# A change to a kernel

A Trainium2 kernel in raw Bass. Each change is traced through the code before it is run; then its result is given, and at the end why.

## The inputs

From the reference program:

~~~python
kernel_name = 'mk_gps_d2_gnn_r8_1b6e70'
~~~

The reference program's inputs, by name, type and shape:

~~~text
x: float32 [2500, 256]
src: int32 [42500]
dst: int32 [42500]
edge_type_8: int32 [42500]
L0_gnn_basis: float32 [4, 256, 256]
L0_gnn_comp: float32 [8, 4]
L0_gnn_loop_weight: float32 [256, 256]
L0_gnn_bias_param: float32 [256]
L0_mix_Wqkv: float32 [768, 256]
L0_mix_bqkv: float32 [768]
L0_mix_Wproj: float32 [256, 256]
L0_mix_bproj: float32 [256]
L0_mix_temperature: float32 [1, 8, 1, 1]
L0_ffn_gate_w: float32 [256, 8]
L0_ffn_gate_b: float32 [8]
L0_ffn_W1: float32 [8, 256, 512]
L0_ffn_b1: float32 [8, 512]
L0_ffn_W2: float32 [8, 512, 256]
L0_ffn_b2: float32 [8, 256]
L1_gnn_W: float32 [8, 256, 64]
L1_gnn_a: float32 [8, 128]
L1_gnn_Wo: float32 [512, 256]
L1_gnn_bo: float32 [256]
L1_mix_Wq: float32 [256, 256]
L1_mix_Wkv: float32 [512, 256]
L1_mix_Wproj: float32 [256, 256]
L1_mix_bproj: float32 [256]
L1_ffn_Wr: float32 [256, 8]
L1_ffn_br: float32 [8]
L1_ffn_W1: float32 [8, 256, 256]
L1_ffn_b1: float32 [8, 256]
L1_ffn_g1: float32 [8, 256]
L1_ffn_be1: float32 [8, 256]
L1_ffn_m1: float32 [8, 256]
L1_ffn_v1: float32 [8, 256]
L1_ffn_W2: float32 [8, 256, 256]
L1_ffn_b2: float32 [8, 256]
L1_ffn_g2: float32 [8, 256]
L1_ffn_be2: float32 [8, 256]
L1_ffn_m2: float32 [8, 256]
L1_ffn_v2: float32 [8, 256]
L1_ffn_Wo: float32 [8, 256, 256]
L1_ffn_bo: float32 [8, 256]
~~~

## The kernel

This version passes the check below. Parts that the changes do not touch are left out, as marked.

~~~python
from contextlib import ExitStack, contextmanager
import concourse.bass as bass
from concourse import mybir
F32 = mybir.dt.float32
F16 = mybir.dt.float16
I32 = mybir.dt.int32
ALU = mybir.AluOpType
ACT = mybir.ActivationFunctionType
AX = mybir.AxisListType.X
ds = bass.ds
P = 128
N = 2500
T = -(-N // P)
NP = T * P
LAST = N - (T - 1) * P
D = 256
K = D // P
# ... lines 18 to 26 left out
H = 8
# ... lines 28 to 31 left out
NBATCH = -(-((E + T * (P - 1)) // P) // BATCH)
# ... lines 33 to 40 left out
WIDTH = [(SUP if NARROW_AT.index(s) % 2 else 1) if s in NARROW_AT else BATCH for s in range(NBATCH)]
CLASS_AT = {BATCH: 0, SUP: QUADS, 1: QUADS + PAIRED}
FIRST_COLUMN = [(CLASS_AT[w] + WIDTH[:s].count(w)) * BATCH for s, w in enumerate(WIDTH)]
# ... lines 44 to 54 left out
        self.eng, self.sem, self.base, self.k = eng, sem, 0, 0
    def inc(self, ins):
        ins.then_inc(self.sem, 1)
        self.k += 1
# ... lines 59 to 74 left out
def tensors(nc, ctx):
    def sb(name, shape, dt=F32):
        return ctx.enter_context(nc.sbuf_tensor(name, shape, dt))
    def ps(name, shape, dt=F32):
        return ctx.enter_context(nc.psum_tensor(name, shape, dt))
    sems = []
    def sem(name):
        sems.append(nc.alloc_semaphore(name))
        return sems[-1]
# ... lines 84 to 88 left out
def layernorm_stats(dve, link, st, stats, mean, var, taken=False):
# ... lines 90 to 99 left out
    link(dve.scalar_tensor_tensor(out=s[:, :, 3], in0=s[:, :, 0], scalar=0.25, in1=s[:, :, 0], op0=ALU.mult, op1=ALU.mult))
    link(dve.tensor_tensor(var[:, :], var[:, :], s[:, :, 3], ALU.add))
XR = 4
MARK = 49152.0
SPREAD = 32 + T
# ... lines 105 to 107 left out
TILES_AT = 5
SQ_AT = 12
PUTS = 4
# ... lines 111 to 113 left out
        sb, ps, sem = tensors(nc, ctx)
# ... lines 115 to 135 left out
        before = sb("before", [P, P], F16)
# ... lines 137 to 156 left out
        spread = sb("spread", [SPREAD, T, EP], F16)
# ... lines 158 to 168 left out
        mean = sb("mean", [P, T])
        sd = sb("sd", [P, T])
        rstd = sb("rstd", [P, T])
        xn = sb("xn", [P, 3, D])
        xT = sb("xT", [P, XR, D])
# ... lines 174 to 181 left out
        p_c = ps("p_c", [P, 512])
# ... lines 183 to 187 left out
        p_h = (p_lv[:, 0], p_lv[:, 1], p_qk[:, 0], p_qk[:, 1])
        x_cleared = sem("x_cleared")
        x_in = [sem(f"x_in{g}") for g in range(NG)]
        w_in = sem("w_in")
# ... lines 192 to 195 left out
        rstd_ready = sem("rstd_ready")
        centered = sem("centered")
        xn_ready = sem("xn_ready")
        transposed = sem("transposed")
        xT_ready = sem("xT_ready")
# ... lines 201 to 239 left out
        h_ready = sem("h_ready")
        h_copied = sem("h_copied")
# ... lines 242 to 391 left out
            def norm(lo, hi):
                s = stats[:, lo * 6:hi * 6].rearrange("p (t c) -> p t c", c=6)
                m, v = mean[:, lo:hi], sd[:, lo:hi]
                for t in range(lo, hi):
                    if t % GT == 0:
                        dve.wait_ge(x_in[t // GT], 16 if t // GT < NG - 1 else 32)
                    link.inc(dve.bn_stats(stats[:, t * 6:(t + 1) * 6], st.x[:, t * D:(t + 1) * D]))
                dve.wait_ge(dv, link.base + link.k)
                link.inc(dve.tensor_tensor(m, s[:, :, 1], s[:, :, 4], ALU.add))
                link.inc(dve.tensor_tensor(s[:, :, 0], s[:, :, 1], s[:, :, 4], ALU.subtract))
                link(dve.tensor_tensor(v, s[:, :, 2], s[:, :, 5], ALU.add))
                link.inc(dve.tensor_scalar(m, m, -0.5, None, ALU.mult))
                link.inc(dve.tensor_scalar(v, v, 1.0 / D, LN_EPS, ALU.mult, ALU.add))
                link(dve.scalar_tensor_tensor(out=s[:, :, 3], in0=s[:, :, 0], scalar=0.25, in1=s[:, :, 0], op0=ALU.mult, op1=ALU.mult))
                link(dve.tensor_tensor(v, v, s[:, :, 3], ALU.add))
                dve.sem_inc(var_ready, 1)
# ... lines 408 to 574 left out
            def deviation(lo, hi, n):
                act.wait_ge(var_ready, n)
                nc.scalar.activation(sd[:, lo:hi], sd[:, lo:hi], ACT.Sqrt).then_inc(sd_ready, 1)
# ... lines 578 to 632 left out
            def turn(t):
                pe.wait_ge(xn_ready, t + 1)
                if t >= 2:
                    pe.wait_ge(xT_ready, t - 1)
                for k in range(K):
                    last = pe.transpose(p_x[:, t % 2, k * P:(k + 1) * P], xn[:, t % 3, k * P:(k + 1) * P], st.ident[:, :])
                last.then_inc(transposed, 1)
# ... lines 640 to 750 left out
        sb, ps, sem = tensors(nc, ctx)
# ... lines 752 to 761 left out
        qT = sb("qT0", [P, 2, 2, 4 * P], BF16)
# ... lines 763 to 770 left out
        p_kv = ps("p_kv", [P, 512])
# ... lines 772 to 906 left out
            def key_features(n):
                dve.wait_ge(kx_ready, 2 * (n + 1))
                if n >= 3:
                    dve.wait_ge(kf_used, n - 2)
                dve.wait_ge(kn_ready, n + 1)
                pair = kx[:, n % 3].rearrange("p i t c -> p (i t) c")
                mate = p_kx[:, n % 2].rearrange("p i t c -> p (i t) c")
                b = mate.ap
                shifts = bass.AP(mate.tensor, mate.offset + 1, [b[0], [48, 4], [1, SHIFTS], [1, DH]])
                dve.tensor_tensor(kf[:, n % 3].rearrange("p i t (j e) -> p (i t) j e", e=DH),
                                  pair[:, :, 0:DH].unsqueeze(2).broadcast_to([P, 4, SHIFTS, DH]), shifts, ALU.mult).then_inc(kf_ready, 1)
                dve.tensor_tensor(pair[:, :, DH:DH + DH // 2], pair[:, :, 0:DH // 2], mate[:, :, 0:DH // 2],
                                  ALU.mult).then_inc(kf_ready, 1)
# ... lines 920 to 946 left out
            def query_features(q, c, i):
                n = CH * q + c
                dve.wait_ge(sel_ready, 12 * q + 2 + 2 * c + i + 1)
                dve.wait_ge(a_ready, 2 * q + i + 1)
                if n >= 3:
                    dve.wait_ge(y_done, n - 2)
                dve.tensor_tensor(fT[:, n % 3, i], a_sb[:, q % 2, i], p_sel[:, i], ALU.mult).then_inc(f_ready, 1)
# ... lines 954 to 1036 left out
            def take_kv(p):
                act.wait_ge(kf_used, HG * (p + 1))
                if p:
                    act.wait_ge(kvs_ready, 3 * p)
                for i in range(2):
                    r = slice(64 * i, 64 * i + DH + 1)
                    nc.scalar.copy(kvT[r, 0:FQ], p_kv[r, :]).then_inc(kvT_ready, 1)
                    nc.scalar.copy(kvT[r, FQ:], p_y[r, 0:FL]).then_inc(kvT_ready, 1)
# ... lines 1045 to 1050 left out
            def take_q(q):
                act.wait_ge(q_turned, q + 1)
                nc.scalar.copy(qT[0:3 * DH, q % 2], p_qT[0:3 * DH]).then_inc(qT_ready, 1)
# ... lines 1054 to 1205 left out
HS = HID0 // P
BT = 4
NBLK = T // BT
NCH = 2 * T
NBM = (2 * NP + NE * (P - 1)) // P
SETS = ((0, 4), (4, 8), (8, 12), (12, 16), (16, 18), (18, 20))
# ... lines 1212 to 1217 left out
        sb, ps, sem = tensors(nc, ctx)
# ... lines 1219 to 1221 left out
        mean = sb("mean_m", [P, T])
        sd = sb("sd_m", [P, T])
        rstd = sb("rstd_m", [P, T])
        xn = sb("xn_m", [P, T * D])
        xT = sb("xT_m", [P, 2, 2 * D])
        p_t = ps("p_t0", [P, 2, 512])
# ... lines 1228 to 1238 left out
        xn_ready = sem("xn_ready0")
        xn_kept = sem("xn_kept0")
        x_turned = sem("x_turned0")
        xT_ready = sem("xT_ready0")
# ... lines 1243 to 1254 left out
            def measure(t):
                dve.wait_ge(o_used, t + 1)
                link.inc(dve.bn_stats(st.stats[:, t * 6:(t + 1) * 6], st.x[:, t * D:(t + 1) * D]))
# ... lines 1258 to 1270 left out
            def invert(n):
                lo, hi = SETS[n]
                dve.wait_ge(sd_ready, n + 1)
                link(dve.reciprocal(rstd[:, lo:hi], sd[:, lo:hi]))
            def norm(t):
                dve.tensor_scalar(xn[:, t * D:(t + 1) * D], st.x[:, t * D:(t + 1) * D], mean[:, t:t + 1], rstd[:, t:t + 1],
                                  ALU.subtract, ALU.mult).then_inc(xn_ready, 1)
# ... lines 1278 to 1314 left out
            def deviation(n):
                lo, hi = SETS[n]
                act.wait_ge(var_ready, n + 1)
                nc.scalar.activation(sd[:, lo:hi], sd[:, lo:hi], ACT.Sqrt).then_inc(sd_ready, 1)
            def take_x(q):
                act.wait_ge(x_turned, q + 1)
                if q > 1:
                    act.wait_ge(gated, 2 * (q - 1))
                nc.scalar.copy(xT[:, q % 2], p_x[:, q % 2]).then_inc(xT_ready, 1)
# ... lines 1324 to 1346 left out
            def turn(t):
                pe.wait_ge(a_ready, t + 1)
                if t >= 2:
                    pe.wait_ge(aT_ready, t - 1)
                for k in range(K):
                    last = pe.transpose(p_t[:, t % 2, k * P:(k + 1) * P], a[:, t % 3, k * P:(k + 1) * P], st.ident[:, :])
                last.then_inc(transposed, 1)
# ... lines 1354 to 1395 left out
        sb, ps, sem = tensors(nc, ctx)
# ... lines 1397 to 1405 left out
        ones = sb("ones_m", [P, P])
# ... lines 1407 to 1423 left out
        hi = sb("hi_m", [P, NCH], F16)
        lo = sb("lo_m", [P, NCH], F16)
        lo_hot = sb("lo_hot_m", [P, NCH // CP, P, CP], F16)
        hi_val = sb("hi_val_m", [P, NCH // CP, NBM, CP], F16)
        after = sb("after_m", [1, NBM, NE])
# ... lines 1429 to 1549 left out
HF = H * HID1
def moe0(nc, io, st):
    RX = 6
    RY = 4
    with ExitStack() as ctx:
        sb, ps, sem = tensors(nc, ctx)
        xg = sb("xg", [P, RX, D])
        xT = sb("xT_g", [P, 2, D])
# ... lines 1558 to 1563 left out
        p_h = ps("p_hg", [P, 2, 512])
# ... lines 1565 to 1567 left out
        xT_ready = sem("xT_ready_g")
        h_ready = sem("h_ready_g")
# ... lines 1570 to 1627 left out
        def _(act):
            def take_x(k):
                act.wait_ge(x_turned, k + 1)
                if k > 1:
                    act.wait_ge(h_ready, k - 1)
                nc.scalar.copy(xT[:, k % 2], p_x[:, k % 2, 0:D]).then_inc(xT_ready, 1)
            def gelu(k):
# ... lines 1635 to 1638 left out
                for s in range(HS):
                    last = nc.scalar.activation(hT[:, k % 2, s * P:(s + 1) * P], p_h[:, k % 2, s * P:(s + 1) * P], ACT.Gelu,
                                                bias=st.b1_all[:, ds(e * HS + s, 1)])
# ... lines 1642 to 1649 left out
        def _(pe):
# ... lines 1651 to 1657 left out
            def first(k):
# ... lines 1659 to 1666 left out
                last.then_inc(h_ready, 1)
# ... lines 1668 to 1685 left out
ROW1 = HF + H
# ... lines 1687 to 1696 stand in the diff
        stats = sb("stats1", [P, T * 6])
# ... lines 1698 to 1716 stand in the diff
        ones = sb("ones1", [2 * H, P])
        span = sb("span1", [P, H])
        widest = sb("widest1", [P, 1])
# ... lines 1720 to 1730 stand in the diff
        came_back = [sem(f"came_back{r}") for r in range(RB)]
        x_added = sem("x_added1")
        xn_ready = sem("xn_ready1")
        transposed = sem("transposed1")
# ... lines 1735 to 1748 stand in the diff
        diag_ready = sem("diag_ready1")
        spread = sem("spread1")
# ... lines 1751 to 1753 left out
        place_stored = sem("place_stored1")
# ... lines 1755 to 1762 stand in the diff
                sp.dma_start(st.d_table[c * P:c * P + n, :], place[0:n, c]).then_inc(place_stored, 16)
            for t in range(T):
                sp.wait_ge(h_copied, t + 1)
                sp.wait_ge(s_taken, t + 1)
                sp.dma_start(st.g_table[t * P:(t + 1) * P, :], row[:, t % 2]).then_inc(row_stored[t % 2], 16)
            for u in range(2):
                sp.wait_ge(row_stored[u], 16 * (T // 2))
            sp.wait_ge(place_stored, 48)
        @block.gpsimd
        def _(pool):
            def clear(t):
                pool.memset(st.acc[:, t * ROW1:(t + 1) * ROW1], 0.0).then_inc(acc_cleared, 1)
            for t in range(T):
                if t >= RB:
                    pool.wait_ge(x_added, t - RB + 1)
                for n in range(2):
                    at = n * T + t
                    pool.indirect_dma_start(back[:, t % RB, n], None, st.y_table,
                                            bass.IndirectOffsetOnAxis(ap=st.pair_slot[:, at:at + 1], axis=0)).then_inc(came_back[t % RB], 16)
# ... lines 1782 to 1785 left out
        def _(dve):
            link = Link(dve, dv)
            def add_back(t):
                x = st.x[:, t * D:(t + 1) * D]
                dve.wait_ge(came_back[t % RB], 32 * (t // RB + 1))
                link(dve.scalar_tensor_tensor(out=x, in0=back[:, t % RB, 0], scalar=st.weight[:, 0, t:t + 1], in1=x, op0=ALU.mult, op1=ALU.add))
                link(dve.scalar_tensor_tensor(out=x, in0=back[:, t % RB, 1], scalar=st.weight[:, 1, t:t + 1], in1=x, op0=ALU.mult, op1=ALU.add))
                dve.sem_inc(x_added, 1)
                link.inc(dve.bn_stats(stats[:, t * 6:(t + 1) * 6], x))
            def measure(lo, hi):
                s = stats[:, lo * 6:hi * 6].rearrange("p (t c) -> p t c", c=6)
                m, v = mean[:, lo:hi], sd[:, lo:hi]
                dve.wait_ge(dv, link.base + link.k)
                link.inc(dve.tensor_tensor(m, s[:, :, 1], s[:, :, 4], ALU.add))
                link.inc(dve.tensor_tensor(s[:, :, 0], s[:, :, 1], s[:, :, 4], ALU.subtract))
                link(dve.tensor_tensor(v, s[:, :, 2], s[:, :, 5], ALU.add))
                link.inc(dve.tensor_scalar(m, m, 0.5, None, ALU.mult))
                link.inc(dve.tensor_scalar(v, v, 1.0 / D, LN_EPS, ALU.mult, ALU.add))
                link(dve.scalar_tensor_tensor(out=s[:, :, 3], in0=s[:, :, 0], scalar=0.25, in1=s[:, :, 0], op0=ALU.mult, op1=ALU.mult))
                link(dve.tensor_tensor(v, v, s[:, :, 3], ALU.add))
                dve.sem_inc(var_ready, 1)
            def invert(n):
# ... lines 1808 to 1879 stand in the diff
            link(dve.tensor_reduce(widest[:, :], span[:, :], AX, ALU.max))
# ... lines 1881 to 1884 left out
        def _(act):
            act.wait_ge(place_turned, 1)
            for c in range(3):
                n = min(P, NSLOT - c * P)
                last = nc.scalar.copy(place[0:n, c], p_c[0:n, 0, c * P:(c + 1) * P])
            last.then_inc(place_ready, 1)
            def deviation(n):
# ... lines 1892 to 1978 stand in the diff
        sb, ps, sem = tensors(nc, ctx)
# ... lines 1980 to 1983 left out
        where = sb("where_g", [P, NR, BATCH, P], BF16)
        ohT = sb("ohT_g", [P, NR, BATCH, P], BF16)
        parts = sb("parts_g", [P, T, 3, NC], BF16)
        node = sb("node_g", [P, NR, BATCH, 3, NC], BF16)
# ... lines 1988 to 1990 left out
        rows_z = sb("rows_z", [P, RZ, H])
# ... lines 1992 to 1999 stand in the diff
        z_stored = sem("z_stored")
# ... lines 2001 to 2010 left out
        where_in = [sem(f"where_in{r}") for r in range(NR)]
# ... lines 2012 to 2019 left out
        msg_ready = sem("msg_ready")
# ... lines 2021 to 2026 stand in the diff
            def gather(s):
                r = s % RING
                if s >= RING:
                    pool.wait_ge(agg_done, UNIT[s - RING + 1])
                for j in range(BATCH):
                    at = FIRST_COLUMN[s] + j
                    pool.indirect_dma_start(rows[:, r, j], None, st.g_table,
                                            bass.IndirectOffsetOnAxis(ap=st.row_src[:, at:at + 1], axis=0)).then_inc(gathered[r], 16)
# ... lines 2035 to 2065 left out
        def _(dve):
# ... lines 2067 to 2097 left out
            def turned_hot(s):
# ... lines 2099 to 2101 left out
                dve.tensor_scalar(ohT[:, s % NR], where[:, s % NR], st.iota_p[:, 0:1], None, ALU.is_equal).then_inc(ohT_ready, 1)
            def tile_of(k):
                return dve.value_load(st.tile_of[0:1, k:k + 1], min_val=0, max_val=T - 1)
            def add_sum(k, tile):
# ... lines 2106 to 2109 left out
                dve.tensor_tensor(out, out, p_a[:, k % NS, :, 0:HALF], ALU.add).then_inc(agg_added, 1)
            def scores(s):
# ... lines 2112 to 2117 left out
                link(dve.tensor_tensor(x, rows[:, s % RING, :, HF:], n[:, :, 0:H], ALU.add))
                link(dve.scalar_tensor_tensor(out=x, in0=x, scalar=LEAK, in1=x, op0=ALU.mult, op1=ALU.max))
                dve.tensor_tensor(x, x, n[:, :, H:], ALU.subtract).then_inc(score_ready, 1)
            def weigh(s):
                dve.wait_ge(ex_ready, s + 1)
# ... lines 2123 to 2134 stand in the diff
            dve.tensor_tensor(parts[:, :, 2], s3, parts[:, :, 1], ALU.subtract).then_inc(split, 1)
            for s in range(NR):
# ... lines 2137 to 2139 left out
            for s in range(NBATCH):
                if s + 1 < NBATCH:
# ... lines 2142 to 2145 left out
                if s + NR < NBATCH:
                    turned_hot(s + NR)
# ... lines 2148 to 2159 stand in the diff
            assert added == NUNIT
        @block.scalar
        def _(act):
            def one_hot(s):
                for j in range(BATCH):
                    at = FIRST_COLUMN[s] + j
                    last = nc.scalar.activation(away[:, s % 2, j], st.iota[:, :], ACT.Abs, bias=st.dloc[:, at:at + 1], scale=-1.0)
                last.then_inc(away_ready, 1)
                if s >= RING:
                    act.wait_ge(agg_done, UNIT[s - RING + 1])
                act.wait_ge(away_ready, s + 1)
                nc.scalar.activation(oh[:, s % RING], away[:, s % 2], ACT.Relu, bias=one[:, 0:1], scale=-1.0).then_inc(oh_ready, 1)
            def nodes(s):
                if s >= NR:
                    act.wait_ge(n_ready, s - NR + 1)
                for g in range(BATCH // WIDTH[s]):
                    at = FIRST_COLUMN[s] + g * WIDTH[s]
# ... lines 2177 to 2179 left out
            def take_n(s):
# ... lines 2181 to 2183 left out
                nc.scalar.copy(n_sb[:, s % 2], p_n[:, 0:EX].rearrange("p (j c) -> p j c", j=BATCH)).then_inc(n_taken, 1)
            def exponents(s):
                act.wait_ge(score_ready, s + 1)
                if s:
                    act.wait_ge(msg_ready, s)
# ... lines 2189 to 2194 stand in the diff
            nc.scalar.activation(one[:, :], st.iota_p[:, 0:1], ACT.Identity, bias=1.0, scale=0.0)
            wide = act.value_load(st.wide_flag[0:1, 0:1], min_val=0, max_val=1)
# ... lines 2197 to 2211 left out
            for s in range(NBATCH):
                if s + 2 < NBATCH:
                    take_n(s + 2)
                if s + 1 < NBATCH:
                    exponents(s + 1)
                if s + 4 < NBATCH:
# ... lines 2218 to 2223 stand in the diff
            with pe.If(wide > 0):
                pe.sem_inc(z_done, 3)
# ... lines 2226 to 2232 left out
            def spread(s, j):
# ... lines 2234 to 2238 left out
                for k in range(3):
                    last = pe.matmul(p_n[:, j * NC:(j + 1) * NC], ohT[:, s % NR, j], node[:, s % NR, j // WIDTH[s], k],
# ... lines 2241 to 2246 stand in the diff
            for s in range(NBATCH):
# ... lines 2248 to 2250 left out
                for j in range(BATCH):
                    w = WIDTH[s]
                    k = UNIT[s] + j // w
                    if j % w == 0 and k >= NS:
                        pe.wait_ge(agg_added, k - NS + 1)
                    for h in range(2):
                        last = pe.matmul(p_a[:, k % NS, h, 0:HALF], oh[:, r, j], rows[:, r, j, h * HALF:(h + 1) * HALF],
                                         start=j % w == 0, stop=j % w == w - 1)
                    if j % w == w - 1:
# ... lines 2260 to 2265 stand in the diff
        w_o, w_p, b_o, b_p = st.w_o1, st.w_p1, st.b_o1, st.b_p1
        den = sb("den", [P, T, H])
        on = sb("on", [P, 2, HF])
        onT = sb("onT", [P, 2, HF])
        d_m = sb("d_m", [P, 2, H])
        at = sb("at", [P, 2, D])
# ... lines 2272 to 2274 left out
        p_t = ps("p_to", [P, 2, 512])
# ... lines 2276 to 2278 left out
        w_in = st.w_in1
# ... lines 2280 to 2307 left out
        def _(pool):
            def bias(t):
# ... lines 2310 to 2324 left out
        def _(dve):
# ... lines 2326 to 2364 left out
            def measure(t):
                dve.wait_ge(summed, t + 1)
                link.inc(dve.bn_stats(st.stats[:, t * 6:(t + 1) * 6], st.x[:, t * D:(t + 1) * D]))
# ... lines 2368 to 2450 left out
def ffn1(nc, io, st):
    with ExitStack() as ctx:
        sb, ps, sem = tensors(nc, ctx)
        par = st.par
        mean = sb("mean_f", [P, T])
        sd = sb("sd_f", [P, T])
        rstd = sb("rstd_f", [P, T])
        xn = sb("xn_f", [P, 2, D])
# ... lines 2459 to 2473 left out
        xn_ready = sem("xn_ready_f")
        turned = sem("turned_f")
        xT_ready = sem("xT_ready_f")
# ... lines 2477 to 2522 left out
            def norm(t):
                if t >= 2:
                    dve.wait_ge(turned, t - 1)
                dve.tensor_scalar(xn[:, t % 2], st.x[:, t * D:(t + 1) * D], mean[:, t:t + 1], rstd[:, t:t + 1],
                                  ALU.subtract, ALU.mult).then_inc(xn_ready, 1)
# ... lines 2528 to 2599 left out
        def _(act):
# ... lines 2601 to 2605 left out
            def take_x(t):
                act.wait_ge(turned, t + 1)
                src = p_y[:, t // 2, 2 * (t % 2)] if t < BT else p_2[:, 0, 0:D]
                nc.scalar.copy(st.xnT[:, :, t * P:(t + 1) * P], src.rearrange("p (k n) -> p k n", k=K)).then_inc(xT_ready, 1)
# ... lines 2610 to 2622 left out
            def relu2(n):
                if n > 1:
                    act.wait_ge(y_ready, sum_of(n - 2) + 1)
                for s in range(K):
                    c = (n % NE) * K + s
                    act.wait_ge(p2_ready, K * n + s + 1)
                    nc.scalar.activation(h2[:, n % 2, s, 0:cols(n)], p_2[:, s, 0:cols(n)], ACT.Relu, bias=par["b2"][:, c:c + 1],
                                         scale=par["g2"][:, c:c + 1]).then_inc(h2_ready, 1)
# ... lines 2631 to 2649 left out
        def _(pe):
            def turn(t):
                out = p_y[:, t // 2, 2 * (t % 2)] if t < BT else p_2[:, 0, 0:D]
                pe.wait_ge(xn_ready, t + 1)
                for k in range(K):
                    last = pe.transpose(out[:, k * P:(k + 1) * P], xn[:, t % 2, k * P:(k + 1) * P], st.ident[:, :])
                last.then_inc(turned, 1)
# ... lines 2657 to 2671 left out
            def first(n):
                e, at = n % NE, (n // NE) * BT * P
# ... lines 2674 to 2704 left out
            def bias(n):
# ... lines 2706 to 2709 left out
                for j in range(BT):
                    r, at = rows(n, j), ((n // NE) * BT + j) * P
# ... lines 2712 to 2748 left out
def program(nc, io):
    with ExitStack() as ctx:
        st = Store()
        def sb(name, shape, dt=F32):
            return ctx.enter_context(nc.sbuf_tensor(name, shape, dt))
        st.x = sb("x", [P, T * D])
        st.ident = sb("ident", [P, P])
        st.iota = sb("iota", [P, P])
        st.w_g0 = sb("w_g0", [P, K, 8])
        st.b_g0 = sb("b_g0", [P, 8])
        st.logit = sb("logit", [P, T, NE])
        st.xn_table = nc.dram_tensor("xn_table", (NP, D), F32).ap()
        st.w_in0 = ctx.enter_context(nc.semaphore("w_in0"))
        st.w_g0_in = ctx.enter_context(nc.semaphore("w_g0_in"))
        st.rowmask = sb("rowmask", [P, 1])
        st.stats = sb("x_stats", [P, T * 6])
        st.row_rel = sb("row_rel", [P, NSLOT], I32)
        st.row_src = sb("row_src", [P, NSLOT + PAD], I32)
        st.dloc = sb("dloc", [P, NSLOT + PAD])
        st.tile_of = sb("tile_of", [1, NSLOT + PAD], I32)
        st.h_table = nc.dram_tensor("h_table", (NP, R * D), F32).ap()
        st.h_rows = st.h_table.rearrange("n (r d) -> (n r) d", r=R)
# ... lines 2771 to 2796 left out
        st.moe_w_in = ctx.enter_context(nc.semaphore("moe_w_in"))
        st.y_table = nc.dram_tensor("y_table", (NBM * P, D), F32).ap()
        st.weight = sb("pair_weight", [P, 2, T])
        st.pair_slot = sb("pair_slot", [P, NCH], I32)
        st.w_h1 = sb("w_h1", [P, K, HF])
        st.w_a1 = sb("w_a1", [P, K, 2 * H])
        with ExitStack() as moe:
            st.w1 = moe.enter_context(nc.sbuf_tensor("w1", [P, NE * K * HID0], F32))
            st.w2 = moe.enter_context(nc.sbuf_tensor("w2", [P, NE * HS * D], F32))
            st.b1_all = moe.enter_context(nc.sbuf_tensor("b1_all", [P, NE * HS], F32))
# ... lines 2807 to 2811 left out
        st.g_table = nc.dram_tensor("g_table", (NP, ROW1), F32).ap()
        st.d_table = nc.dram_tensor("d_table", (NSLOT, P), mybir.dt.bfloat16).ap()
        st.z_table = nc.dram_tensor("z_table", (NP, H), F32).ap()
        with ExitStack() as gat:
            st.s_all = gat.enter_context(nc.sbuf_tensor("s_all", [P, T * 2 * H], F32))
# ... lines 2817 to 2819 left out
            st.context = gat.enter_context(nc.sbuf_tensor("context", [P, 2, P + 1], F32))
# ... lines 2821 to 2823 left out
            st.qT = gat.enter_context(nc.sbuf_tensor("qT", [P, T * D], F32))
            st.xnT = st.qT[:, :].rearrange("p (k n) -> p k n", k=K)
            st.iota_p = gat.enter_context(nc.sbuf_tensor("iota_p", [P, 1], F32))
            st.acc = gat.enter_context(nc.sbuf_tensor("acc", [P, T * ROW1], F32))
            st.w_o1 = gat.enter_context(nc.sbuf_tensor("w_o1", [P, HF // P, D], F32))
            st.w_p1 = gat.enter_context(nc.sbuf_tensor("w_p1", [P, K, D], F32))
# ... lines 2830 to 2835 stand in the diff
                return gat.enter_context(nc.sbuf_tensor(name, shape, F32))
            st.ffn_w_in = [gat.enter_context(nc.semaphore(f"ffn_w_in{e}")) for e in range(NE)]
            st.par_in = gat.enter_context(nc.semaphore("par_in"))
# ... lines 2839 to 2864 left out
    io, fed = {}, {}
# ... lines 2866 to 2868 left out
        io[name] = nc.dram_tensor(f"in_{name}", a.shape, _mybir.dt.from_np(a.dtype), kind="ExternalInput").ap()
# ... lines 2870 to 2873 left out
~~~

## The check

Each version is built for the chip and then run in the instruction-level simulator with its race detector on. The run must end, and the outputs must be finite and agree with the reference within bounds. A version can fail by a data race, a semaphore race, a deadlock, NaN or inf, wrong values, a read of memory that it has not written, or a refusal by the build. The simulator fills memory that was never written with NaN and refuses most reads of bytes that still belong to an earlier tile.

## Change 1, to the kernel above

~~~diff
--- before.py
+++ after.py
@@ -1687,10 +1687,8 @@
 LEAK = 0.2
 S_RANGE = 40.0
 RB = 4
-GROUPS = ((0, 1), (1, 2), (2, 4), (4, 6), (6, 9), (9, 13), (13, 20))
-ADDED = ((2, 3), (4,), (5,), (6, 7), (8,), (9, 10), (11,), (12,), (13, 14), (15, 16), (17, 18), (19,)) + ((),) * 8
-FIRST = {lo: n for n, (lo, _) in enumerate(GROUPS) if n >= 2}
-assert GROUPS[-1][1] == T
+XN = 4
+GROUPS = ((0, 1), (1, 2)) + tuple((t, t + 2) for t in range(2, T - 2, 2)) + ((T - 2, T - 1), (T - 1, T))
 def front1(nc, io, st):
     with ExitStack() as ctx:
         sb, ps, sem = tensors(nc, ctx)
@@ -1698,19 +1696,12 @@
         mean = sb("mean1", [P, T])
         sd = sb("sd1", [P, T])
         rstd = sb("rstd1", [P, T])
-        xn = sb("xn1", [P, 2, D])
-        xT = sb("xT1", [P, 2, D])
+        lift = sb("lift1", [P, T])
+        xn = sb("xn1", [P, XN, D])
         w_h = st.w_h1
         w_a = st.w_a1
         back = sb("back1", [P, RB, 2, D])
-        w_kv = sb("w_kv1", [P, K, 2 * D])
-        w_q = sb("w_q1", [P, K, D])
-        live = sb("live1", [P, T])
         row = sb("row1", [P, 2, ROW1])
-        neg = sb("neg1", [P, 2, 2 * D])
-        k_f = sb("k_f1", [P, 2, D])
-        v_m = sb("v_m1", [P, 2, 2, P + 1])
-        context = st.context
         ends = sb("ends1", [P, 2 * H])
         end = sb("end1", [2 * H, 1])
         diag = sb("diag1", [2 * H, 2 * H])
@@ -1720,11 +1711,9 @@
         place = sb("place1", [P, 3, P], mybir.dt.bfloat16)
         diag_p = sb("diag_p1", [P, P])
         p_t = ps("p_t1", [P, 2, 512])
-        p_h = ps("p_h1", [P, 512])
-        p_kv = ps("p_kv1", [P, 2, 512])
-        p_q = ps("p_q1", [P, 512])
+        p_h = ps("p_h1", [P, 2, 512])
+        p_q = ps("p_q1", [P, 2, 512])
         p_c = ps("p_c1", [P, 2, 512])
-        w_in = sem("w_in1")
         dv = sem("dv_front1")
         var_ready = sem("var_ready1")
         sd_ready = sem("sd_ready1")
@@ -1735,14 +1724,9 @@
         xT_ready = sem("xT_ready1")
         h_ready = sem("h_ready1")
         h_copied = sem("h_copied1")
-        kv_ready = sem("kv_ready1")
-        kv_used = sem("kv_used1")
+        rstd_ready = sem("rstd_ready1")
         q_ready = sem("q_ready1")
-        q_used = sem("q_used1")
         s_taken = sem("s_taken1")
-        neg_ready = sem("neg_ready1")
-        exp_ready = sem("exp_ready1")
-        c_ready = sem("c_ready1")
         row_stored = [sem(f"row_stored{u}") for u in range(2)]
         ends_ready = sem("ends_ready1")
         ends_turned = sem("ends_turned1")
@@ -1755,8 +1739,8 @@
         block = ctx.enter_context(nc.Block())
         @block.sync
         def _(sp):
-            sp.dma_start(w_kv[:, :, :], io["wkv1"].rearrange("(k p) o -> p k o", p=P)).then_inc(w_in, 16)
-            sp.dma_start(w_q[:, :, :], io["wq1"].rearrange("(k p) o -> p k o", p=P)).then_inc(w_in, 16)
+            sp.dma_start(st.w_kv1[:, :, :], io["wkv1"].rearrange("(k p) o -> p k o", p=P)).then_inc(st.w_kv_in, 16)
+            sp.dma_start(st.w_q1[:, :, :], io["wq1"].rearrange("(k p) o -> p k o", p=P)).then_inc(st.w_kv_in, 16)
             sp.wait_ge(place_ready, 1)
             for c in range(3):
                 n = min(P, NSLOT - c * P)
@@ -1808,72 +1792,39 @@
                 lo, hi = GROUPS[n]
                 dve.wait_ge(sd_ready, n + 1)
                 link(dve.reciprocal(rstd[:, lo:hi], sd[:, lo:hi]))
-            def norm(t):
+                dve.scalar_tensor_tensor(out=lift[:, lo:hi], in0=mean[:, lo:hi], scalar=-1.0, in1=rstd[:, lo:hi],
+                                         op0=ALU.mult, op1=ALU.mult).then_inc(rstd_ready, 1)
+            def take(t):
+                dve.wait_ge(q_ready, t + 1)
                 if t >= 2:
-                    dve.wait_ge(transposed, t - 1)
-                dve.tensor_scalar(xn[:, t % 2], st.x[:, t * D:(t + 1) * D], mean[:, t:t + 1], rstd[:, t:t + 1],
-                                  ALU.subtract, ALU.mult).then_inc(xn_ready, 1)
-            def take(t):
-                u = t % 2
-                dve.wait_ge(kv_ready, t + 1)
-                if t:
-                    dve.wait_ge(exp_ready, t)
-                if t >= 2:
-                    dve.wait_ge(c_ready, t - 1)
-                dve.tensor_scalar(neg[:, u, 0:D], p_kv[:, u, 0:D], 0.0, None, ALU.min)
-                link.inc(dve.tensor_scalar(v_m[:, u, :, 0:P], p_kv[:, u, D:].rearrange("p (c e) -> p c e", c=2), live[:, t:t + 1], None, ALU.mult))
-                link.inc(dve.tensor_copy(v_m[:, u, :, P:P + 1], live[:, t:t + 1].unsqueeze(1).broadcast_to([P, 2, 1])))
-                dve.wait_ge(q_ready, t + 1)
-                dve.tensor_scalar(neg[:, u, D:], p_q[:, 0:D], 0.0, None, ALU.min).then_inc(neg_ready, 1)
-                if t >= 2:
-                    dve.wait_ge(row_stored[u], 16 * (t // 2))
-                dve.tensor_copy(row[:, u, HF:], p_q[:, D:D + H])
-                dve.tensor_copy(st.s_all[:, t * 2 * H:(t + 1) * 2 * H], p_q[:, D:D + 2 * H]).then_inc(s_taken, 1)
-            def features(t):
-                u = t % 2
-                dve.wait_ge(exp_ready, t + 1)
-                dve.scalar_tensor_tensor(out=k_f[:, u], in0=p_kv[:, u, 0:D], scalar=0.0, in1=neg[:, u, 0:D],
-                                         op0=ALU.max, op1=ALU.add).then_inc(kv_used, 1)
-                dve.scalar_tensor_tensor(out=st.qT[:, t * D:(t + 1) * D], in0=p_q[:, 0:D], scalar=0.0, in1=neg[:, u, D:],
-                                         op0=ALU.max, op1=ALU.add).then_inc(q_used, 1)
+                    dve.wait_ge(row_stored[t % 2], 16 * (t // 2))
+                dve.tensor_copy(row[:, t % 2, HF:], p_q[:, t % 2, 0:H])
+                dve.tensor_copy(st.s_all[:, t * 2 * H:(t + 1) * 2 * H], p_q[:, t % 2, 0:2 * H]).then_inc(s_taken, 1)
             link(dve.tensor_tensor(diag_p[:, :], st.ident[:, :], st.iota[:, :], ALU.mult))
             link(dve.tensor_reduce(st.iota_p[:, :], diag_p[:, :], AX, ALU.add))
-            link(dve.memset(live[:, :], 1.0))
-            link(dve.tensor_copy(live[:, T - 1:T], st.rowmask[:, :]))
             link(dve.memset(st.cb[:, :, :], 0.0))
             link(dve.memset(ones[:, :], 1.0))
-            for n in range(2):
-                add_back(n)
-                measure(*GROUPS[n])
+            for n, (lo, hi) in enumerate(GROUPS):
+                for t in range(lo, hi):
+                    add_back(t)
+                measure(lo, hi)
+                if n:
+                    for t in range(*GROUPS[n - 1]):
+                        take(t)
                 invert(n)
-                norm(n)
-            for t in range(T):
-                take(t)
-                for u in ADDED[t][0:1]:
-                    add_back(u)
-                features(t)
-                for u in ADDED[t][1:]:
-                    add_back(u)
-                starting = FIRST.get(t + 2)
-                if starting is not None:
-                    measure(*GROUPS[starting])
-                    invert(starting)
-                if t + 2 < T:
-                    norm(t + 2)
+            take(T - 1)
             dve.wait_ge(s_taken, T)
             s3 = st.s_all[:, :].rearrange("p (t c) -> p c t", t=T)[:, 0:H, :]
             link.inc(dve.tensor_reduce(ends[:, 0:H], s3, AX, ALU.max))
             link(dve.tensor_reduce(span[:, :], s3, AX, ALU.min))
             link(dve.tensor_scalar(ends[:, H:], span[:, :], -1.0, None, ALU.mult))
             dve.sem_inc(ends_ready, 1)
-            dve.wait_ge(c_ready, T)
-            link(dve.tensor_copy(context[:, :, :], p_c[:, :, 0:P + 1]))
             dve.wait_ge(ends_turned, 1)
-            link(dve.tensor_reduce(end[:, :], p_q[0:2 * H, 0:P], AX, ALU.max))
+            link(dve.tensor_reduce(end[:, :], p_c[0:2 * H, 1, 0:P], AX, ALU.max))
             link(dve.tensor_scalar(diag[:, :], st.ident[0:2 * H, 0:2 * H], end[:, 0:1], None, ALU.mult))
             dve.sem_inc(diag_ready, 1)
             dve.wait_ge(spread, 1)
-            link(dve.tensor_copy(ends[:, :], p_kv[:, 0, 0:2 * H]))
+            link(dve.tensor_copy(ends[:, :], p_c[:, 1, P:P + 2 * H]))
             link.inc(dve.tensor_copy(st.s_max[:, :], ends[:, 0:H]))
             link(dve.tensor_tensor(span[:, :], ends[:, 0:H], ends[:, H:], ALU.add))
             link(dve.tensor_scalar(st.s_unit[:, :], span[:, :], 1.0 / S_RANGE, 1.0, ALU.mult, ALU.max))
@@ -1892,87 +1843,80 @@
                 lo, hi = GROUPS[n]
                 act.wait_ge(var_ready, n + 1)
                 nc.scalar.activation(sd[:, lo:hi], sd[:, lo:hi], ACT.Sqrt).then_inc(sd_ready, 1)
+            def norm(t):
+                if t >= XN:
+                    act.wait_ge(transposed, t - XN + 1)
+                nc.scalar.activation(xn[:, t % XN], st.x[:, t * D:(t + 1) * D], ACT.Identity, bias=lift[:, t:t + 1],
+                                     scale=rstd[:, t:t + 1]).then_inc(xn_ready, 1)
             def take_x(t):
                 act.wait_ge(transposed, t + 1)
-                if t >= 2:
-                    act.wait_ge(h_ready, t - 1)
-                nc.scalar.copy(xT[:, t % 2], p_t[:, t % 2, 0:D]).then_inc(xT_ready, 1)
-            deviation(0)
-            take_x(0)
-            deviation(1)
-            for t in range(T):
-                if t + 1 < T:
-                    take_x(t + 1)
-                act.wait_ge(neg_ready, t + 1)
-                nc.scalar.activation(neg[:, t % 2], neg[:, t % 2], ACT.Exp).then_inc(exp_ready, 1)
-                starting = FIRST.get(t + 2)
-                if starting is not None:
-                    deviation(starting)
+                nc.scalar.copy(st.qT[:, t * D:(t + 1) * D], p_t[:, t % 2, 0:D]).then_inc(xT_ready, 1)
+            def take_h(t):
                 act.wait_ge(h_ready, t + 1)
                 if t >= 2:
                     act.wait_ge(row_stored[t % 2], 16 * (t // 2))
-                nc.scalar.copy(row[:, t % 2, 0:HF], p_h[:, :]).then_inc(h_copied, 1)
+                nc.scalar.copy(row[:, t % 2, 0:HF], p_h[:, t % 2]).then_inc(h_copied, 1)
+            for n, (lo, hi) in enumerate(GROUPS):
+                deviation(n)
+                act.wait_ge(rstd_ready, n + 1)
+                for t in range(lo, hi):
+                    norm(t)
+                for t in range(lo, hi):
+                    take_x(t)
+                if n:
+                    for t in range(*GROUPS[n - 1]):
+                        take_h(t)
+            take_h(T - 1)
         @block.tensor
         def _(pe):
             for c in range(3):
                 n = min(P, NSLOT - c * P)
                 last = pe.transpose(p_c[0:n, 0, c * P:(c + 1) * P], st.dloc[:, c * P:c * P + n], st.ident[:, :])
             last.then_inc(place_turned, 1)
-            pe.wait_ge(w_in, 32)
             pe.wait_ge(place_ready, 1)
             def turn(t):
                 pe.wait_ge(xn_ready, t + 1)
                 if t >= 2:
                     pe.wait_ge(xT_ready, t - 1)
                 for k in range(K):
-                    last = pe.transpose(p_t[:, t % 2, k * P:(k + 1) * P], xn[:, t % 2, k * P:(k + 1) * P], st.ident[:, :])
+                    last = pe.transpose(p_t[:, t % 2, k * P:(k + 1) * P], xn[:, t % XN, k * P:(k + 1) * P], st.ident[:, :])
                 last.then_inc(transposed, 1)
-            def context_product(t):
-                pe.wait_ge(kv_used, t + 1)
-                for c in range(2):
-                    last = pe.matmul(p_c[:, c, 0:P + 1], k_f[:, t % 2, c * P:(c + 1) * P], v_m[:, t % 2, c], start=t == 0, stop=t == T - 1)
-                last.then_inc(c_ready, 1)
             turn(0)
-            for t in range(T):
-                pe.wait_ge(xT_ready, t + 1)
-                halves = [xT[:, t % 2, k * P:(k + 1) * P] for k in range(K)]
-                if t >= 2:
-                    pe.wait_ge(kv_used, t - 1)
-                for k in range(K):
-                    last = pe.matmul(p_kv[:, t % 2], halves[k], w_kv[:, k], start=k == 0, stop=k == K - 1)
-                last.then_inc(kv_ready, 1)
-                if t:
-                    pe.wait_ge(q_used, t)
-                for c in range(2):
+            for n, (lo, hi) in enumerate(GROUPS):
+                for t in range(lo, hi):
+                    pe.wait_ge(xT_ready, t + 1)
+                    halves = [st.qT[:, t * D + k * P:t * D + (k + 1) * P] for k in range(K)]
+                    if t >= 2:
+                        pe.wait_ge(s_taken, t - 1)
                     for k in range(K):
-                        pe.matmul(p_q[:, c * P:(c + 1) * P], w_q[:, k, c * P:(c + 1) * P], halves[k], start=k == 0, stop=k == K - 1)
-                for k in range(K):
-                    last = pe.matmul(p_q[:, D:D + 2 * H], halves[k], w_a[:, k], start=k == 0, stop=k == K - 1)
-                last.then_inc(q_ready, 1)
-                if t + 1 < T:
-                    turn(t + 1)
-                if t:
-                    context_product(t - 1)
-                if t:
-                    pe.wait_ge(h_copied, t)
-                for k in range(K):
-                    last = pe.matmul(p_h[:, :], halves[k], w_h[:, k], start=k == 0, stop=k == K - 1)
-                last.then_inc(h_ready, 1)
-            context_product(T - 1)
+                        last = pe.matmul(p_q[:, t % 2, 0:2 * H], halves[k], w_a[:, k], start=k == 0, stop=k == K - 1)
+                    last.then_inc(q_ready, 1)
+                    if t + 1 == hi and hi < T:
+                        for u in range(*GROUPS[n + 1]):
+                            turn(u)
+                    if t >= 2:
+                        pe.wait_ge(h_copied, t - 1)
+                    for k in range(K):
+                        last = pe.matmul(p_h[:, t % 2], halves[k], w_h[:, k], start=k == 0, stop=k == K - 1)
+                    last.then_inc(h_ready, 1)
             pe.wait_ge(ends_ready, 1)
-            pe.transpose(p_q[0:2 * H, 0:P], ends[:, :], st.ident[:, :]).then_inc(ends_turned, 1)
+            pe.transpose(p_c[0:2 * H, 1, 0:P], ends[:, :], st.ident[:, :]).then_inc(ends_turned, 1)
             pe.wait_ge(diag_ready, 1)
-            pe.matmul(p_kv[:, 0, 0:2 * H], ones[:, :], diag[:, :], start=True, stop=True).then_inc(spread, 1)
+            pe.matmul(p_c[:, 1, P:P + 2 * H], ones[:, :], diag[:, :], start=True, stop=True).then_inc(spread, 1)
 def attend(nc, io, st):
     RING = 6
     NR = 4
-    NS = 3
+    NS = 2
     HALF = ROW1 // 2
     NC = 2 * H
     EX = BATCH * NC
     UNIT = [sum(BATCH // w for w in WIDTH[:s]) for s in range(NBATCH + 1)]
     UNIT_COLUMN = [FIRST_COLUMN[s] + j for s in range(NBATCH) for j in range(0, BATCH, WIDTH[s])]
     NUNIT = UNIT[NBATCH]
+    SPAN = 8
+    KV_AT, CONTEXT_AT, Q_AT = (0, 3), (4, 7), (5, 6)
+    TAKE_KV, TAKE_Q = (2, 5), SPAN
+    assert T // 2 * SPAN + 2 < NBATCH - NR
     RZ = 3
     BF16 = mybir.dt.bfloat16
     with ExitStack() as ctx:
@@ -1992,8 +1936,15 @@
         idx_z = sb("idx_z", [P, RZ], I32)
         oh_z = sb("oh_z", [P, 2, P])
         zsum = sb("zsum", [P, T * H])
+        low = sb("low_g", [P, 2 * D])
+        k_f = sb("k_f_g", [P, 2, D])
+        v_m = sb("v_m_g", [P, 2, 2, P + 1])
         p_n = ps("p_n", [P, 512])
         p_e = ps("p_e", [P, 512])
+        p_kv = ps("p_kv_g", [P, 512])
+        p_q = p_kv
+        p_cb = ps("p_c_g", [P, 512])
+        p_c = p_cb[:, 0:2 * (P + 1)].rearrange("p (c n) -> p c n", c=2)
         p_a = ps("p_ag", [P, NS, 2, 512])
         p_z = p_a[:, 0]
         z_ready = sem("z_ready")
@@ -2021,6 +1972,17 @@
         agg_done = sem("agg_done_g")
         agg_added = sem("agg_added_g")
         gathered = [sem(f"gathered_g{r}") for r in range(RING)]
+        kv_done = sem("kv_done_g")
+        k_low = sem("k_low_g")
+        k_exp = sem("k_exp_g")
+        v_taken = sem("v_taken_g")
+        k_made = sem("k_made_g")
+        c_done = sem("c_done_g")
+        q_done = sem("q_done_g")
+        q_low = sem("q_low_g")
+        q_exp = sem("q_exp_g")
+        q_made = sem("q_made_g")
+        q_pairs = st.qT[:, :].rearrange("p (m t c n) -> p m c t n", t=2, c=2, n=P)
         block = ctx.enter_context(nc.Block())
         @block.gpsimd
         def _(pool):
@@ -2123,12 +2085,32 @@
                 feats = rows[:, s % RING, :, 0:HF].rearrange("p j (h o) -> p j h o", h=H)
                 ex = p_e[:, 0:BATCH * H].rearrange("p (j h) -> p j h", j=BATCH)
                 dve.tensor_tensor(feats, feats, ex.unsqueeze(3).broadcast_to([P, BATCH, H, HID1]), ALU.mult).then_inc(msg_ready, 1)
+            def key_features(t):
+                dve.wait_ge(k_exp, t + 1)
+                if t >= 2:
+                    dve.wait_ge(c_done, t - 1)
+                dve.scalar_tensor_tensor(out=k_f[:, t % 2], in0=p_kv[:, 0:D], scalar=0.0, in1=low[:, 0:D],
+                                         op0=ALU.max, op1=ALU.add).then_inc(k_made, 1)
+            def query_features(m):
+                dve.wait_ge(q_exp, m + 1)
+                dve.scalar_tensor_tensor(out=st.qT[:, m * 2 * D:(m + 1) * 2 * D], in0=p_q[:, :], scalar=0.0, in1=low[:, :],
+                                         op0=ALU.max, op1=ALU.add).then_inc(q_made, 1)
+            def behind(s):
+                m, phase = divmod(s - 1, SPAN)
+                if m < T // 2 and phase in TAKE_KV:
+                    key_features(2 * m + TAKE_KV.index(phase))
+                m, phase = divmod(s - 1 - TAKE_Q, SPAN)
+                if 0 <= m < T // 2 and phase == 0:
+                    query_features(m)
             def context_blocks():
+                dve.wait_ge(c_done, T)
+                link(dve.tensor_copy(st.context[:, :, :], p_c))
                 for g in range(4):
                     r = slice(g * DH, (g + 1) * DH)
                     for c in range(2):
                         dve.tensor_copy(st.cb[r, c, g * DH:(g + 1) * DH], st.context[r, c, g * DH:(g + 1) * DH])
                         dve.tensor_copy(st.cb[r, c, P + g:P + g + 1], st.context[r, c, P:P + 1])
+            link(dve.memset(v_m[:, :, :, P:], 1.0))
             link(dve.tensor_copy(parts[:, :, 0], s3))
             link(dve.tensor_tensor(s3, s3, parts[:, :, 0], ALU.subtract))
             link(dve.tensor_copy(parts[:, :, 1], s3))
@@ -2148,12 +2130,13 @@
                 if s == NBATCH - NR:
                     context_blocks()
                 weigh(s)
-                now = max(0, UNIT[s] - 1, UNIT[s + 1] - 3)
+                now = max(0, UNIT[s] - 1, UNIT[s + 1] - NS)
                 after = max(now, UNIT[s + 1] - 2, UNIT[s]) if s + 1 < NBATCH else NUNIT
                 tiles = [tile_of(UNIT_COLUMN[k]) for k in range(added, after)]
                 while added < now:
                     add_sum(added, tiles.pop(0))
                     added += 1
+                behind(s)
             for tile in tiles:
                 add_sum(added, tile)
                 added += 1
@@ -2189,6 +2172,36 @@
                 nc.scalar.activation(rows[:, s % RING, :, HF:], score[:, s % 2], ACT.Exp)
                 nc.scalar.activation(p_e[:, 0:BATCH * H].rearrange("p (j h) -> p j h", j=BATCH), score[:, s % 2],
                                      ACT.Exp).then_inc(ex_ready, 1)
+            def take_kv(t):
+                act.wait_ge(kv_done, t + 1)
+                if t >= 2:
+                    act.wait_ge(c_done, t - 1)
+                if t:
+                    act.wait_ge(k_made, t)
+                if t >= 2 and t % 2 == 0:
+                    act.wait_ge(q_made, t // 2 - 1)
+                nc.scalar.activation(low[:, 0:D], p_kv[:, 0:D], ACT.Relu, scale=-1.0).then_inc(k_low, 1)
+                v = p_kv[:, D:].rearrange("p (c e) -> p c e", c=2)
+                if t == T - 1:
+                    nc.scalar.copy(v_m[:, t % 2, :, P:], st.rowmask[:, 0:1].unsqueeze(1).broadcast_to([P, 2, 1]))
+                    nc.scalar.activation(v_m[:, t % 2, :, 0:P], v, ACT.Copy, scale=st.rowmask[:, 0:1]).then_inc(v_taken, 1)
+                else:
+                    nc.scalar.copy(v_m[:, t % 2, :, 0:P], v).then_inc(v_taken, 1)
+                act.wait_ge(k_low, t + 1)
+                nc.scalar.activation(low[:, 0:D], low[:, 0:D], ACT.Exp, scale=-1.0).then_inc(k_exp, 1)
+            def take_q(m):
+                act.wait_ge(q_done, m + 1)
+                act.wait_ge(k_made, 2 * m + 2)
+                nc.scalar.activation(low[:, :], p_q[:, :], ACT.Relu, scale=-1.0).then_inc(q_low, 1)
+                act.wait_ge(q_low, m + 1)
+                nc.scalar.activation(low[:, :], low[:, :], ACT.Exp, scale=-1.0).then_inc(q_exp, 1)
+            def behind(s):
+                m, phase = divmod(s, SPAN)
+                if m < T // 2 and phase in TAKE_KV:
+                    take_kv(2 * m + TAKE_KV.index(phase))
+                m, phase = divmod(s - TAKE_Q, SPAN)
+                if 0 <= m < T // 2 and phase == 0:
+                    take_q(m)
             s3 = st.s_all[:, :].rearrange("p (t c) -> p t c", t=T)
             for h in range(H):
                 nc.scalar.activation(z[:, :, h], s3[:, :, h], ACT.Exp, bias=st.z_bias[:, h:h + 1], scale=st.z_scale[:, h:h + 1]).then_inc(z_ready, 1)
@@ -2218,6 +2231,7 @@
                     one_hot(s + 4)
                 if s + NR < NBATCH:
                     nodes(s + NR)
+                behind(s)
         @block.tensor
         def _(pe):
             wide = pe.value_load(st.wide_flag[0:1, 0:1], min_val=0, max_val=1)
@@ -2241,6 +2255,44 @@
                                      start=k == 0, stop=k == 2)
                 if j == BATCH - 1:
                     last.then_inc(n_ready, 1)
+            def kv_half(t, k):
+                if k == 0 and t:
+                    pe.wait_ge(k_made, t)
+                    pe.wait_ge(v_taken, t)
+                if k == 0 and t == 0:
+                    pe.wait_ge(st.w_kv_in, 32)
+                if k == 0 and t >= 2 and t % 2 == 0:
+                    pe.wait_ge(q_made, t // 2)
+                at = t * D + k * P
+                last = pe.matmul(p_kv[:, :], st.qT[:, at:at + P], st.w_kv1[:, k], start=k == 0, stop=k == K - 1)
+                if k == K - 1:
+                    last.then_inc(kv_done, 1)
+            def q_part(m, c, k):
+                if c == 0 and k == 0:
+                    pe.wait_ge(k_made, 2 * m + 2)
+                    pe.wait_ge(v_taken, 2 * m + 2)
+                last = pe.matmul(p_q[:, :].rearrange("p (t c n) -> p c t n", t=2, c=2)[:, c], st.w_q1[:, k, c * P:(c + 1) * P], q_pairs[:, m, k],
+                                 start=k == 0, stop=k == K - 1)
+                if c == 1 and k == K - 1:
+                    last.then_inc(q_done, 1)
+            def context_half(t, c):
+                if c == 0:
+                    pe.wait_ge(k_made, t + 1)
+                    pe.wait_ge(v_taken, t + 1)
+                last = pe.matmul(p_c[:, c], k_f[:, t % 2, c * P:(c + 1) * P], v_m[:, t % 2, c], start=t == 0, stop=t == T - 1,
+                                 skip_group_check=True)
+                if c == 1:
+                    last.then_inc(c_done, 1)
+            def between(s, j):
+                m, phase = divmod(s, SPAN)
+                if m >= T // 2 or j % 2 == 0:
+                    return
+                if phase in KV_AT:
+                    kv_half(2 * m + KV_AT.index(phase), j // 2)
+                if phase in CONTEXT_AT:
+                    context_half(2 * m + CONTEXT_AT.index(phase), j // 2)
+                if phase in Q_AT:
+                    q_part(m, Q_AT.index(phase), j // 2)
             for s in range(3):
                 for j in range(BATCH):
                     spread(s, j)
@@ -2260,6 +2312,7 @@
                         last.then_inc(agg_done, 1)
                     if s + 3 < NBATCH:
                         spread(s + 3, j)
+                    between(s, j)
 def out1(nc, io, st):
     with ExitStack() as ctx:
         sb, ps, sem = tensors(nc, ctx)
@@ -2830,6 +2883,9 @@
             st.b_o1 = gat.enter_context(nc.sbuf_tensor("b_o1", [P, D], F32))
             st.b_p1 = gat.enter_context(nc.sbuf_tensor("b_p1", [P, D], F32))
             st.w_in1 = gat.enter_context(nc.semaphore("w_in_o1"))
+            st.w_kv1 = gat.enter_context(nc.sbuf_tensor("w_kv1", [P, K, 2 * D], F32))
+            st.w_q1 = gat.enter_context(nc.sbuf_tensor("w_q1", [P, K, D], F32))
+            st.w_kv_in = gat.enter_context(nc.semaphore("w_kv_in"))
             front1(nc, io, st)
             attend(nc, io, st)
             def gat_sb(name, shape):
~~~

### Trace

1. Hunks in order.
 - Constants: `XN = 4`, and new `GROUPS` (0,1), (1,2), (2,4) ... (16,18), (18,19), (19,20). `ADDED` and `FIRST` go.
 - front1 buffers: `lift` is new and `xn` has four slots. `xT`, `neg`, `k_f`, `v_m`, `live` and the local weights go.
 - front1 PSUM: `p_t`, `p_h`, `p_q`, `p_c`, two banks each.
 - front1 semaphores: `rstd_ready` is added; the kv, neg, exp, c, `q_used` and `w_in` ones go.
 - SP: the weights load into `st.w_kv1` and `st.w_q1` on `st.w_kv_in`.
 - front1 DVE, ACT and PE: new loops. `norm` moves to ACT and x transposed goes into `st.qT`.
 - attend: `NS` goes 3 to 2. `low`, `k_f`, `v_m`, `p_kv` (also `p_q`), `p_cb`/`p_c` and ten semaphores are new.
 - attend DVE, ACT and PE: `behind`, `between` and their helpers; `context_blocks` copies the context.
 - program: allocates the two weights and the semaphore.

2. PSUM count. front1 has 2+2+2+2 = 8 banks. attend has `p_n` 1, `p_e` 1, `p_kv` 1, `p_cb` 1 and `p_a` 2x2 = 4, so 8. Both fit. `p_c` is a view of 258 fp32 columns of one bank: c=0 has columns 0..128 and c=1 has 129..257.

3. front1 first trips: does the loop close on itself? ACT does deviation(0), waits `rstd_ready` 1, then norm(0) and take_x(0). PE does turn(0), then q(0). DVE's n=1 does add_back(1), measure, take(0) (`q_ready` 1, already coming), then invert(1). PE's turn(1) waits `xn_ready` 2 from ACT norm(1), then issues h(0). ACT take_h(0) follows take_x(1). No cycle.

4. Middle trip, group (4,6). DVE take(2) and take(3) need `q_ready` 4. PE issues q(3) before turn(4), so invert(3) is reached. take(3) needs `row_stored[1]` 16, which needs take_h(1), issued in ACT's n=2 trip. norm(4) needs `transposed` 1 and norm(5) needs 2. h(3) needs `h_copied` 2, also from the n=2 trip. Last trip: group (19,20) runs take(18) and then invert; take(19) waits `q_ready` 20 after turn(19). It drains.

5. front1 values. `lift` is mean times -1 times rstd, so ACT computes x*rstd - mean*rstd, the same norm. The reciprocal's `link` completes before `lift` reads it, and ACT waits on the increment attached to `lift`. Slot t%2 of `p_q` is rewritten only after `s_taken` t-1. `ends` is transposed into `p_c` bank 1, columns 0..127, and the spread goes to 128..143 after `diag_ready`, so the DVE reduction has finished.

6. Removed waits. `pe.wait_ge(w_in, 32)` guarded `w_kv` and `w_q` only. The new reader of `st.w_kv1`, `kv_half(0, 0)`, has `pe.wait_ge(st.w_kv_in, 32)`, two DMAs of 16, and `q_part`, the new reader of `st.w_q1`, comes after it on PE. `live` becomes the memset of ones in column P of `v_m`, plus the `rowmask` branch at t=19. Both are in place before `v_taken` releases PE.

7. Layout of q. `q_pairs[:, m, k]` has (t, n) over the halves that take_x wrote, and the output view [:, c] has (t, n) too. query_features writes 512 columns back in (t, c, n) order, which is the old order. q(m) has read these tiles before `q_done`, and kv(2m) and kv(2m+1) earlier, so the in-place overwrite is ordered.

8. Is `low` or `p_kv` reused early? take_kv(2) waits `q_made` >= 0, which is empty. However `kv_done` 3 comes only after `kv_half(2, 0)` waited for `q_made` 1, so query_features(0) has finished reading. Odd t waits `k_made`, and PE also waits `v_taken`. ACT's Relu(-x) then Exp(-low) gives exp(min(x,0)), as before.

9. Is there a cycle among the engines in attend? The worst place is PE s=8m+5, j=1, waiting `k_made` 2m+2 from DVE's trip 8m+6. With full-width batches that DVE trip adds first only up to unit `UNIT[s] - 1` exclusive, which is batch 8m+4, already aggregated. spread(8m+7) was issued in PE trip 8m+4. `behind(s)` precedes the remaining add_sum, so PE is released. For m=9, q_made is reached at DVE trip 81, and the assert bounds NBATCH. A narrow batch at phase 5 or 6 would be different, but `NARROW_AT` is in the omitted lines. That stays open.

10. Is the `q_part` accumulation sound? c=0 runs k=0,1 at phase 5 and c=1 runs k=0,1 at phase 6. The start at c=1 clears the bits of c=0, whose group is already closed. Its data stay.

11. Context accumulation is the contrasting case. The line is `pe.matmul(p_c[:, c], ..., start=t == 0, stop=t == T - 1, skip_group_check=True)`. Both c share one bank and all four quadrants, and both groups stay open from t=0 to t=19.
 - s=4, j=1: (t=0, c=0), start. It clears the bank's bits, writes columns 0..128 and sets their bits.
 - s=4, j=3: (t=0, c=1), start. The Trainium skill's PSUM page says that such a matmul clears the written bits of the whole 2 KiB bank over the quadrants it touches, not just of its own columns. The bits of 0..128 are now clear; 129..257 are set.
 - s=7, j=1: (t=1, c=0), no start. Bits clear, so it overwrites: tile 0's partial sum is lost.
 - s=7, j=3: (t=1, c=1), no start. Bits set, so it adds, correctly.
 - Trips t=2..19 add in both halves.
 The c=0 half ends as the sum over tiles 1..19, and the c=1 half as the sum over 0..19.

12. Does anything restore tile 0? Nothing else writes `p_cb`, and DVE copies `p_c` after `c_done` 20 into `st.context`, from which `st.cb` is filled. The old version had each c in its own bank of `p_c1`, so its starts never met. `skip_group_check=True` asks that overlapping groups not be objected to. Every byte is written and finite; 128 of 2500 nodes are missing from both the products and the key sums of half the heads.

13. Remaining places. `NS` 2: PE's unit k waits `agg_added` k-1, and in wide trips DVE has added `UNIT[s] - 1` units before it matters. SBUF grows in attend by 2048+2048+2064 bytes plus 6144 for the weights; the total cannot be formed. context_blocks waits `c_done` 20, produced at PE s=79, well before trip NBATCH-4.

14. Weighing. The cleared written bits in `p_cb` occur on every schedule, since PE issues in program order. They give finite, wrong context values for four of the heads. A deadlock depends on narrow positions not shown, and space on a sum not shown. The forecast is wrong values; the remaining doubt is whether a loss of one tile in twenty stays within the bounds.

Verdict before the run: it gives wrong values (chance of passing: 9 in 100).

### Result

The version passed the check.

## Why change 1 passed

A near version failed with a data race:

~~~text
PsumBankConflict: PSUM bank conflict (core 0): DVE READ(p_q1) and the earlier PE WRITE(p_q1) both use PSUM bank 4, partitions 0-31, and nothing orders them: the earlier instruction is PE instruction #3014 and engine DVE is only synchronized with PE instructions through #3010.
Prior Instruction I-18946 :  PE Matmult out=[dt.float32@p_q1_set+48:[[512, 128], [1, 16]]] in=[dt.float32@w_a1_set+16:[[32, 128], [1, 16]], dt.float32@qT_set+896:[[5120, 128], [1, 128]]] start_tensor_calc=False stop_tensor_calc=True tile_size=(128, 128) tile_position=(0, 0)  update:S[q_ready1]++1
[cut]
~~~

From that version to this one (the hunks that bear on the fault; 3 others are left out):

~~~diff
--- before.py
+++ after.py
@@ -1713,5 +1713,5 @@
         p_t = ps("p_t1", [P, 2, 512])
         p_h = ps("p_h1", [P, 2, 512])
-        p_q = ps("p_q1", [P, 512])
+        p_q = ps("p_q1", [P, 2, 512])
         p_c = ps("p_c1", [P, 2, 512])
         dv = sem("dv_front1")
@@ -1799,7 +1799,6 @@
                 if t >= 2:
                     dve.wait_ge(row_stored[t % 2], 16 * (t // 2))
-                at = t % XN * 2 * H
-                dve.tensor_copy(row[:, t % 2, HF:], p_q[:, at:at + H])
-                dve.tensor_copy(st.s_all[:, t * 2 * H:(t + 1) * 2 * H], p_q[:, at:at + 2 * H]).then_inc(s_taken, 1)
+                dve.tensor_copy(row[:, t % 2, HF:], p_q[:, t % 2, 0:H])
+                dve.tensor_copy(st.s_all[:, t * 2 * H:(t + 1) * 2 * H], p_q[:, t % 2, 0:2 * H]).then_inc(s_taken, 1)
             link(dve.tensor_tensor(diag_p[:, :], st.ident[:, :], st.iota[:, :], ALU.mult))
             link(dve.tensor_reduce(st.iota_p[:, :], diag_p[:, :], AX, ALU.add))
@@ -1888,9 +1887,8 @@
                     pe.wait_ge(xT_ready, t + 1)
                     halves = [st.qT[:, t * D + k * P:t * D + (k + 1) * P] for k in range(K)]
-                    if t >= XN:
-                        pe.wait_ge(s_taken, t - XN + 1)
-                    at = t % XN * 2 * H
+                    if t >= 2:
+                        pe.wait_ge(s_taken, t - 1)
                     for k in range(K):
-                        last = pe.matmul(p_q[:, at:at + 2 * H], halves[k], w_a[:, k], start=k == 0, stop=k == K - 1)
+                        last = pe.matmul(p_q[:, t % 2, 0:2 * H], halves[k], w_a[:, k], start=k == 0, stop=k == K - 1)
                     last.then_inc(q_ready, 1)
                     if t + 1 == hi and hi < T:
~~~

The first risk is `p_q` in front1. PE fills tile t+1 while DVE may still read tile t. Now `p_q[:, t % 2, 0:2 * H]` puts the two in separate banks, and `pe.wait_ge(s_taken, t - 1)` holds a bank's next write until its last reader, take(t-2), is done. The near version packed four slots into one bank, with `pe.wait_ge(s_taken, t - XN + 1)`. That ordered the columns but not the bank. Its PE write, at `p_q1_set+48` from `qT_set+896`, is tile 3, k=1. The DVE read is likely take(2), or an earlier one. The rule comes from the message and the PSUM page: two engines must not use one bank and quadrant unordered.

In attend, `p_q = p_kv` is held by `k_made`, `v_taken` and `q_made` waits before each refill.

The two `start=t == 0` groups in `p_cb` are not cleared by any printed line. By the PSUM page the second start clears the first's bits, so tile 0 of c=0 is overwritten. The pass shows either that the simulator clears less than the page says, or that the error stayed within bounds; the result does not say which. On a chip: not run, and the page predicts the loss.

The trace in hindsight. Steps 11 and 12 read `start=t == 0` in a shared bank by the page's rule, and that reading stands for the chip. Step 14 then took it as a failed check. Two things were assumed: that the simulator clears the whole bank, and that the loss exceeds the bounds. The second had a printed warning: tile 0 is 128 of 2500 nodes, and column P of `v_m` carries the key sum, so numerator and denominator lose the same tile, as step 12 itself noted. No size of error was estimated. The printed code alone does not settle the first.

Step 5 gave the slot wait but did not say that `t % 2` selects a bank, which is what prevents the near version's race. Step 9 left out PE's middle wait: kv_half(2m+2) at s=8m+8 needs `q_made` m+1 from DVE trip 8m+9. For full-width batches that trip adds only up to batch 8m+7, so it closes.

To carry over. When small PSUM slots written by PE and read by DVE are ring-buffered, check that the waits order whole banks and not only columns. When two open accumulation groups share a bank, judge the chip by the bit-clearing rule, but estimate the lost share against the bounds before forecasting a failed check.
